# A change to a kernel

A Trainium2 kernel in raw Bass. Each change is traced through the code before it is run; then its result is given, and at the end why.

## The inputs

From the reference program:

~~~python
kernel_name = 'mk_flamingo_gated_d1_seqx_r4_5f0d0f'
~~~

The reference program's inputs, by name, type and shape:

~~~text
x: float32 [32, 112, 256]
ctx_1024: float32 [32, 375, 256]
fside_Bx16_0: float32 [32, 16]
g_xattn: float32 [1]
g_ffn: float32 [1]
L0_xattn_ln1_w: float32 [256]
L0_xattn_ln1_b: float32 [256]
L0_xattn_ln2_w: float32 [256]
L0_xattn_ln2_b: float32 [256]
L0_xattn_Wq: float32 [256, 1024]
L0_xattn_Wkv: float32 [256, 2048]
L0_xattn_Wout: float32 [1024, 256]
L0_ffn_w1: float32 [1024, 256]
L0_ffn_b1: float32 [1024]
L0_ffn_w2: float32 [256, 1024]
L0_ffn_b2: float32 [256]
~~~

## The kernel

This version passes the check below. Parts that the changes do not touch are left out, as marked.

~~~python
import concourse.bass as bass
from concourse import mybir
F32 = mybir.dt.float32
F16 = mybir.dt.float16
ALU = mybir.AluOpType
ACT = mybir.ActivationFunctionType
X = mybir.AxisListType.X
B, SQ, D = 32, 112, 256
SK, H, DH = 375, 16, 64
INNER = H * DH
FF = 1024
P = 128
KC = D // P
IC = INNER // P
TT, TP = 3, SK // 3
HALF = 512
QPAD = 128
EPS = 1e-5
W_SCALE = 64.0
ROUND = 1.5 * 2 ** 23
QMAX = 127.0
PAIRS = H // 2
SLOTS = PAIRS
JOBS = [
    (0, "V01", 0), (0, "V02", 0), (0, "O0", -1),
    (1, "K0", 1), (1, "V10", 0), (1, "K1", 1),
    (2, "XT", -2), (2, "Q1", 0), (2, "K2", 1), (2, "ZX", 1),
    (3, "F0", -2), (3, "V11", 0), (3, "K3", 1), (3, "O1", -1),
    (4, "F1", -2), (4, "K4", 1), (4, "V12", 0), (4, "HT", -3),
    (5, "WO", -1), (5, "F2", -3),
    (6, "K5", 1), (6, "K6", 1), (6, "Q0", 1),
    (7, "K7", 1), (7, "V00", 1), (7, "Z0", 2), (7, "Z1", 2),
]
WORK_BANKS = 3
assert len(JOBS) % WORK_BANKS == 0
USES = len(JOBS) // WORK_BANKS
INDEX = {name: n for n, (_, name, _) in enumerate(JOBS)}
FIRST, LAST = -2, B + 2
LOOP = (4, B - 3)
def bank_of(name):
    return INDEX[name] % WORK_BANKS
def alive(batch):
    return not isinstance(batch, int) or 0 <= batch < B
def is_first(it, n):
    return isinstance(it, int) and it == n
def uses_until(it, name):
    if not isinstance(it, int):
        return (it - LOOP[0]) * USES + uses_until(LOOP[0], name)
    j = INDEX[name]
    n = sum(alive(t + off) for t in range(FIRST, it) for m, (_, _, off) in enumerate(JOBS)
            if m % WORK_BANKS == j % WORK_BANKS)
    return n + sum(alive(it + JOBS[m][2]) for m in range(j % WORK_BANKS, j + 1, WORK_BANKS))
def iterations(eng, body, between=None):
    for it in range(FIRST, LOOP[0]):
        body(it)
        if between:
            between(it)
    with eng.Fori(LOOP[0], LOOP[1]) as it:
        body(it)
    for it in range(LOOP[1], LAST + 1):
        body(it)
def build(nc, x, ctx, fside, g_x, g_f, ln1w, ln1b, ln2w, ln2b, wq, wkv, wout, w1, b1, w2, b2, out):
    from contextlib import ExitStack
    with ExitStack() as st:
        def sb(name, shape, dt=F32):
            return st.enter_context(nc.sbuf_tensor(name, shape, dt))
        def sem(name):
            return st.enter_context(nc.semaphore(name))
        stage = sb("stage", [P, 12 * INNER])
        wkv_f = stage[:, 0:4 * INNER].rearrange("p (k n) -> p k n", k=KC)
        wq_f = stage[:, 4 * INNER:6 * INNER].rearrange("p (k n) -> p k n", k=KC)
        wout_f = stage[:, 6 * INNER:8 * INNER].rearrange("p (k n) -> p k n", k=IC)
        w1_f = stage[:, 8 * INNER:10 * INNER].rearrange("p (k n) -> p k n", k=KC)
        w2_f = stage[:, 10 * INNER:12 * INNER].rearrange("p (k n) -> p k n", k=FF // P)
        x1_b2 = stage[0:SQ, 0:B * D]
        wkv_h, wkv_l = sb("wkv_h", [P, KC, 2 * INNER], F16), sb("wkv_l", [P, KC, 2 * INNER], F16)
        wq_h, wq_l = sb("wq_h", [P, KC, INNER], F16), sb("wq_l", [P, KC, INNER], F16)
        wout_h, wout_l = sb("wout_h", [P, IC, D], F16), sb("wout_l", [P, IC, D], F16)
        w1_t, w2_t = sb("w1_t", [P, KC, FF], F16), sb("w2_t", [P, FF // P, D], F16)
        ident, ident_h = sb("ident", [P, P]), sb("ident_h", [P, P], F16)
        ones, minus_half, round_col = sb("ones", [P, P]), sb("minus_half", [P, 4]), sb("round_col", [P, 1])
        lnw1, lnb1, lnw2, lnb2 = (sb(n, [P, KC]) for n in ("lnw1", "lnb1", "lnw2", "lnb2"))
        side, side_mul, side_add = (sb(n, [P, B, IC]) for n in ("side", "side_mul", "side_add"))
        gates, tanh_x, tanh_f = sb("gates", [P, 2]), sb("tanh_x", [P, 1]), sb("tanh_f", [P, 1])
        tanh_xs = sb("tanh_xs", [P, 1])
        b1_row, b2_row = sb("b1_row", [SQ, FF]), sb("b2_row", [SQ, D])
        w_abs, w_mean, w_inv = sb("w_abs", [P, 2]), sb("w_mean", [P, 2]), sb("w_inv", [P, 2])
        ctx_in, ctx_n = sb("ctx_in", [TP, TT, D]), sb("ctx_n", [TP, TT, D])
        x_in, x_n = sb("x_in", [SQ, D]), sb("x_n", [SQ, D])
        ctx_bn, ctx_mv, ctx_ve, ctx_rs = sb("ctx_bn", [TP, TT, 6]), sb("ctx_mv", [TP, TT, 2]), sb("ctx_ve", [TP, TT]), sb("ctx_rs", [TP, TT])
        x_bn, x_mv, x_ve, x_rs = sb("x_bn", [SQ, 6]), sb("x_mv", [SQ, 2]), sb("x_ve", [SQ, 1]), sb("x_rs", [SQ, 1])
        zf, zxf = sb("zf", [P, KC, SK]), sb("zxf", [P, KC, SQ])
# ... lines 93 to 96 left out
        k_h, k_l = sb("k_h", [P, IC, SK], F16), sb("k_l", [P, IC, SK], F16)
        v_h, v_l = sb("v_h", [TP, TT, INNER], F16), sb("v_l", [TP, TT, INNER], F16)
        q_f = sb("q_f", [P, IC, SQ])
        q_h, q_l = sb("q_h", [P, IC, SQ], F16), sb("q_l", [P, IC, SQ], F16)
        neg_max, row_sum, row_inv = sb("neg_max", [SQ, 2]), sb("row_sum", [SQ, H]), sb("row_inv", [SQ, H])
        prob = sb("prob", [SQ, 2, 2, SK])
        pt_h, pt_l = sb("pt_h", [TP, 2, 2, TT, QPAD], F16), sb("pt_l", [TP, 2, 2, TT, QPAD], F16)
        attn = sb("attn", [SQ, INNER])
        ot_h, ot_l = sb("ot_h", [P, IC, SQ], F16), sb("ot_l", [P, IC, SQ], F16)
        x_res, x1 = sb("x_res", [SQ, D]), sb("x1", [SQ, D])
        x1_bn, x1_mv, x1_ve, x1_c = sb("x1_bn", [SQ, 6]), sb("x1_mv", [SQ, 2]), sb("x1_ve", [SQ, 1]), sb("x1_c", [SQ, 1])
        xc, xr, xq = sb("xc", [SQ, D]), sb("xr", [SQ, D]), sb("xq", [SQ, D], F16)
        amax1, clip1, inv1, qs1, deq1 = (sb(n, [SQ, 1]) for n in ("amax1", "clip1", "inv1", "qs1", "deq1"))
        xqt = sb("xqt", [P, KC, SQ], F16)
        hid, hid_g, hid_r = sb("hid", [SQ, FF]), sb("hid_g", [SQ, FF]), sb("hid_r", [SQ, FF])
        hid_q = sb("hid_q", [SQ, FF], F16)
        ssq, inv_ff, eps_col, g_ms, g_ve, g_rs = (sb(n, [SQ, 1]) for n in ("ssq", "inv_ff", "eps_col", "g_ms", "g_ve", "g_rs"))
        amax2, clip2, inv2, qs2, deq2, deq2t = (sb(n, [SQ, 1]) for n in ("amax2", "clip2", "inv2", "qs2", "deq2", "deq2t"))
        hqt = sb("hqt", [P, FF // P, SQ], F16)
        y = sb("y", [SQ, D])
        ps_s = st.enter_context(nc.psum_tensor("ps_s", [P, 2, HALF], F32))
        ps_t = st.enter_context(nc.psum_tensor("ps_t", [P, 2, HALF], F32))
        ps_o = st.enter_context(nc.psum_tensor("ps_o", [P, HALF], F32))
        work = st.enter_context(nc.psum_tensor("work", [P, WORK_BANKS, HALF], F32))
        wk_in, wv_in, wq_in, wout_in, w1_in, w2_in, small_in = (sem(n) for n in ("wk_in", "wv_in", "wq_in", "wout_in", "w1_in", "w2_in", "small_in"))
        ctx_loaded, x_loaded, res_loaded, y_stored = (sem(n) for n in ("ctx_loaded", "x_loaded", "res_loaded", "y_stored"))
        consts_ready, gates_ready, side_ready, abs_ready, abs_summed, mean_ready = (sem(n) for n in (
            "consts_ready", "gates_ready", "side_ready", "abs_ready", "abs_summed", "mean_ready"))
        hi_split, lo_split, tern_rounded, tern_ready = (sem(n) for n in ("hi_split", "lo_split", "tern_rounded", "tern_ready"))
        full = [sem(f"full{b}") for b in range(WORK_BANKS)]
        evacuated = [sem(f"evacuated{b}") for b in range(WORK_BANKS)]
        hi_done = sem("hi_done")
        ctx_stats, ctx_rstd, ctx_normed, z_hi, z_ready, z_copied = (sem(n) for n in (
            "ctx_stats", "ctx_rstd", "ctx_normed", "z_hi", "z_ready", "z_copied"))
        zx_hi = sem("zx_hi")
        zx_ready, quant2_ready, scaled2 = sem("zx_ready"), sem("quant2_ready"), sem("scaled2")
        x1_stats, x1_rms, x1_b2_ready, xq_ready, gelu_done, hid_sq, scaled, quant_ready, g_rms, hq_ready = (sem(n) for n in (
            "x1_stats", "x1_rms", "x1_b2_ready", "xq_ready", "gelu_done", "hid_sq", "scaled", "quant_ready", "g_rms", "hq_ready"))
        scored, max_ready, exp_done, turned, pt_hi, pt_lo, pv_done = (sem(n) for n in (
            "scored", "max_ready", "exp_done", "turned", "pt_hi", "pt_lo", "pv_done"))
        o_normed, q_hi, q_ready = sem("o_normed"), sem("q_hi"), sem("q_ready")
        HI_JOBS = [n for _, n, _ in JOBS if n[0] in "VK" or n in ("O0", "O1")]
        def hi_until(it, name):
            if not isinstance(it, int):
                return (it - LOOP[0]) * len(HI_JOBS) + hi_until(LOOP[0], name)
            off = {n: o for _, n, o in JOBS}
            n = sum(alive(t + off[m]) for t in range(FIRST, it) for m in HI_JOBS)
            return n + sum(alive(it + off[m]) for m in HI_JOBS[:HI_JOBS.index(name) + 1])
        block = st.enter_context(nc.Block())
        @block.sync
        def _(sp):
            def load_ctx(b):
                sp.dma_start(ctx_in[:], ctx[b].rearrange("(t p) d -> p t d", p=TP)).then_inc(ctx_loaded, 16)
            def load_x(b):
                sp.dma_start(x_in[:], x[b]).then_inc(x_loaded, 16)
            load_ctx(0)
            load_x(0)
            wkv_v = wkv.rearrange("(k p) n -> p k n", p=P)
            sp.dma_start(wkv_f[:, :, 0:INNER], wkv_v[:, :, 0:INNER]).then_inc(wk_in, 16)
            for dst, src in ((lnw1, ln1w), (lnb1, ln1b), (lnw2, ln2w), (lnb2, ln2b)):
                sp.dma_start(dst[:], src).then_inc(small_in, 16)
            sp.dma_start(gates[:, 0:1], g_x.partition_broadcast(P)).then_inc(small_in, 16)
            sp.dma_start(gates[:, 1:2], g_f.partition_broadcast(P)).then_inc(small_in, 16)
            for r in range(2):
                sp.dma_start(side[DH * r:DH * (r + 1)].rearrange("p b c -> p (b c)"),
                             fside[r:r + 1, :].partition_broadcast(DH)).then_inc(small_in, 16)
            sp.dma_start(b1_row[:], b1.partition_broadcast(SQ)).then_inc(small_in, 16)
            sp.dma_start(b2_row[:], b2.partition_broadcast(SQ)).then_inc(small_in, 16)
            sp.dma_start(wq_f, wq.rearrange("(k p) n -> p k n", p=P)).then_inc(wq_in, 16)
            sp.dma_start(wkv_f[:, :, INNER:2 * INNER], wkv_v[:, :, INNER:2 * INNER]).then_inc(wv_in, 16)
            sp.dma_start(wout_f, wout.rearrange("(k p) n -> p k n", p=P)).then_inc(wout_in, 16)
            sp.dma_start(w1_f, w1.rearrange("(k p) n -> p k n", p=P)).then_inc(w1_in, 16)
            sp.dma_start(w2_f, w2.rearrange("(k p) n -> p k n", p=P)).then_inc(w2_in, 16)
            def body(it):
                if alive(it - 1):
                    if not isinstance(it, int) or it > 1:
                        sp.wait_ge(x1_b2_ready, it - 1)
                    sp.dma_start(x_res[:], x[it - 1]).then_inc(res_loaded, 16)
                if alive(it + 3):
                    sp.wait_ge(ctx_normed, it + 3)
                    load_ctx(it + 3)
                    load_x(it + 3)
                if alive(it + 1):
                    if alive(it):
                        sp.wait_ge(evacuated[bank_of("V12")], uses_until(it, "V12"))
                    else:
                        sp.wait_ge(z_ready, it + 2)
                    sp.dma_start(zv_flat[:], z_flat[:]).then_inc(z_copied, 16)
                if alive(it - 3):
                    sp.wait_ge(evacuated[bank_of("F2")], uses_until(it, "F2"))
                    sp.dma_start(out[it - 3], y[:]).then_inc(y_stored, 16)
            iterations(sp, body)
            sp.wait_ge(y_stored, 16 * B)
        @block.gpsimd
        def _(pool):
            g = nc.gpsimd
            g.memset(minus_half[:], -0.5)
            g.memset(ones[:], 1.0)
            g.memset(inv_ff[:], 1.0 / FF)
            g.memset(eps_col[:], EPS)
            g.memset(round_col[:], ROUND)
            g.memset(ident[:], 0.0)
            g.memset(ident_h[:], 0.0)
            pool.drain()
            for t in (ident, ident_h):
                g.affine_select(out=t[:], in_=t[:], compare_op=ALU.not_equal, fill=1.0, base=0,
                                pattern=[[-1, P]], channel_multiplier=1)
            g.memset(pt_h[:], 0.0)
            g.memset(pt_l[:], 0.0).then_inc(consts_ready, 1)
            pool.drain()
            pool.wait_ge(small_in, 16 * 10)
            f = DH ** -0.5
            g.tensor_scalar(side_mul[:], side[:], f / W_SCALE, f / W_SCALE, ALU.mult, ALU.add)
            g.tensor_scalar(side_add[:], side[:], f, 0.0, ALU.mult, ALU.add)
            pool.wait_ge(gates_ready, 1)
            g.tensor_scalar(tanh_xs[:], tanh_x[:], 1.0 / W_SCALE, 0.0, ALU.mult, ALU.add)
            g.tensor_scalar(b2_row[:], b2_row[:], tanh_f[0:SQ, :], 0.0, ALU.mult, ALU.add).then_inc(side_ready, 1)
            def q_lo(b, h):
                c = slice(4 * h, 4 * h + 4)
                pool.wait_ge(q_hi, 2 * b + 1 + h)
                g.tensor_tensor(q_l[:, c, :], q_f[:, c, :], q_h[:, c, :], ALU.subtract).then_inc(q_ready, 1)
            def body(it):
                if alive(it - 3):
                    pool.drain()
                    pool.wait_ge(hid_sq, it - 2)
                    g.tensor_tensor(g_ms[:], ssq[:], inv_ff[:], ALU.mult)
                    pool.drain()
                    g.tensor_tensor(g_ve[:], g_ms[:], eps_col[:], ALU.add)
                    pool.drain()
                    g.tensor_tensor(g_rs[:], g_ve[:], minus_half[0:SQ, 0:1], ALU.pow).then_inc(g_rms, 1)
                if alive(it):
                    q_lo(it, 1)
                if alive(it + 1):
                    pool.wait_ge(zx_hi, it + 2)
                    g.tensor_tensor(zx[:, 1], zxf[:], zx[:, 0], ALU.subtract).then_inc(zx_ready, 1)
                if alive(it + 2):
                    pool.wait_ge(ctx_stats, it + 3)
                    g.tensor_tensor(ctx_rs[:], ctx_ve[:], minus_half[0:TP, 0:TT], ALU.pow)
                    g.tensor_tensor(x_rs[:], x_ve[:], minus_half[0:SQ, 0:1], ALU.pow).then_inc(ctx_rstd, 1)
                if alive(it - 1):
                    pool.wait_ge(x1_stats, it)
                    g.tensor_tensor(x1_c[:], x1_ve[:], minus_half[0:SQ, 0:1], ALU.pow).then_inc(x1_rms, 1)
                    g.tensor_tensor(x1_b2[:, bass.ds((it - 1) * D, D)], x1[:], b2_row[:], ALU.add).then_inc(x1_b2_ready, 1)
                if alive(it + 1):
                    q_lo(it + 1, 0)
                if alive(it + 2):
                    pool.wait_ge(z_hi, it + 3)
                    g.tensor_tensor(z[:, 1], zf[:], z[:, 0], ALU.subtract).then_inc(z_ready, 1)
            iterations(pool, body)
        @block.scalar
        def _(act):
            a = nc.scalar
            def split_hi(loaded, w, hi_part):
                act.wait_ge(loaded, 16)
                a.activation(hi_part, w, ACT.Identity, scale=W_SCALE).then_inc(hi_split, 1)
            split_hi(wk_in, wkv_f[:, :, 0:INNER], wkv_h[:, :, 0:INNER])
            act.wait_ge(small_in, 16 * 10)
            a.activation(tanh_x[:], gates[:, 0:1], ACT.Tanh)
            a.activation(tanh_f[:], gates[:, 1:2], ACT.Tanh).then_inc(gates_ready, 1)
            def setup(it):
                if it == -2:
                    split_hi(wq_in, wq_f, wq_h[:])
                    split_hi(wv_in, wkv_f[:, :, INNER:2 * INNER], wkv_h[:, :, INNER:2 * INNER])
            def hi(it, name, dst, src):
                b = bank_of(name)
                act.wait_ge(full[b], uses_until(it, name))
                a.activation(dst, src, ACT.Identity, scale=1.0 / W_SCALE if name[0] in "VK" else 1.0).then_inc(hi_done, 1)
            def job(it, name, b):
                bank = bank_of(name)
                if name[0] == "V":
                    half, t = int(name[1]), int(name[2])
                    hi(it, name, v_h[:, t, half * HALF:(half + 1) * HALF], work[0:TP, bank, :])
                if name[0] == "K":
                    hi(it, name, k_h[:, int(name[1]), :], work[:, bank, 0:SK])
                if name[0] == "O":
                    c = 4 * int(name[1])
                    hi(it, name, ot_h[:, c:c + 4, :], work[:, bank, 0:4 * SQ].rearrange("p (c q) -> p c q", c=4))
                if name[0] == "Q":
                    act.wait_ge(full[bank], uses_until(it, name))
                    for m in range(4):
                        c = 4 * int(name[1]) + m
                        mul, add = (t[:].rearrange("p b c -> p (b c)")[:, bass.ds(b * IC + c, 1)] for t in (side_mul, side_add))
                        i = a.activation(q_f[:, c, :], work[:, bank, m * SQ:(m + 1) * SQ], ACT.Identity, bias=add, scale=mul)
                    i.then_inc(evacuated[bank], 1)
                if name in ("Z0", "Z1"):
                    c = int(name[1])
                    act.wait_ge(full[bank], uses_until(it, name))
                    a.activation(zf[:, c, :], work[:, bank, 0:SK], ACT.Identity, bias=lnb1[:, c:c + 1],
                                 scale=lnw1[:, c:c + 1]).then_inc(evacuated[bank], 1)
                if name == "ZX":
                    act.wait_ge(full[bank], uses_until(it, name))
                    for c in range(KC):
                        i = a.activation(zxf[:, c, :], work[:, bank, c * SQ:(c + 1) * SQ], ACT.Identity, bias=lnb2[:, c:c + 1],
                                         scale=lnw2[:, c:c + 1])
                    i.then_inc(evacuated[bank], 1)
            def turn_hi(b, p):
                act.wait_ge(turned, b * PAIRS + p + 1)
                if p >= 2 or not isinstance(b, int) or b > 0:
                    act.wait_ge(pv_done, b * PAIRS + p - 1)
                a.activation(pt_h[:, p % 2, :, :, 0:SQ], ps_t[0:TP, :, 0:TT * SQ].rearrange("p h (t q) -> p h t q", t=TT),
                             ACT.Identity).then_inc(pt_hi, 1)
            def before_pair(it, s):
                if is_first(it, -1) and s == 3:
                    split_hi(wout_in, wout_f, wout_h[:])
                if is_first(it, 0) and s in (1, 2):
                    w = (w1_f, w2_f)[s - 1]
                    act.wait_ge(mean_ready, 1)
                    a.activation(w, w, ACT.Identity, bias=round_col[:], scale=w_inv[:, s - 1:s]).then_inc(tern_rounded, 1)
                if s == 0 and alive(it - 3):
                    a.activation(hid[:], hid_g[:], ACT.Square, accum_out=ssq[:]).then_inc(hid_sq, 1)
                if s == 1 and alive(it - 2):
                    act.wait_ge(quant_ready, it - 1)
                    a.activation(xr[:], xc[:], ACT.Identity, bias=round_col[0:SQ, :], scale=qs1[:]).then_inc(scaled, 1)
                if s == 3 and alive(it - 3):
                    act.wait_ge(quant2_ready, it - 2)
                    a.activation(hid_r[:], hid_g[:], ACT.Identity, bias=round_col[0:SQ, :],
                                 scale=qs2[:]).then_inc(scaled2, 1)
                if s == 5 and alive(it - 2):
                    act.wait_ge(evacuated[bank_of("F1")], uses_until(it, "F1"))
                    a.activation(hid_g[:], hid[:], ACT.Gelu).then_inc(gelu_done, 1)
            def body(it):
                act.drain()
                for s in range(SLOTS):
                    before_pair(it, s)
                    if s == 0 and alive(it - 1):
                        turn_hi(it - 1, PAIRS - 1)
                    if s > 0 and alive(it):
                        turn_hi(it, s - 1)
                    if alive(it):
                        act.wait_ge(max_ready, it * PAIRS + s + 1)
                        for h in range(2):
                            e = a.activation(prob[:, s % 2, h, :], ps_s[0:SQ, h, 0:SK], ACT.Exp, bias=neg_max[:, h:h + 1],
                                             accum_out=row_sum[:, 2 * s + h:2 * s + h + 1])
                        e.then_inc(exp_done, 1)
                    for slot, name, off in JOBS:
                        if slot == s and alive(it + off):
                            job(it, name, it + off)
            iterations(act, body, setup)
        @block.vector
        def _(dve):
            v = nc.vector
            def split_lo(n, w, hi_part, lo_part):
                dve.wait_ge(hi_split, n)
                for k in range(w.shape[1]):
                    i = v.scalar_tensor_tensor(out=lo_part[:, k, :], in0=w[:, k, :], scalar=W_SCALE, in1=hi_part[:, k, :],
                                               op0=ALU.mult, op1=ALU.subtract)
                i.then_inc(lo_split, 1)
            def setup(it):
                if it == -2:
                    split_lo(1, wkv_f[:, :, 0:INNER], wkv_h[:, :, 0:INNER], wkv_l[:, :, 0:INNER])
                    dve.wait_ge(small_in, 16 * 10)
                    dve.wait_ge(side_ready, 1)
            def prepare_weights(it, s):
                if is_first(it, -1):
                    if s == 1:
                        split_lo(2, wq_f, wq_h, wq_l)
                    if s == 3:
                        split_lo(3, wkv_f[:, :, INNER:2 * INNER], wkv_h[:, :, INNER:2 * INNER], wkv_l[:, :, INNER:2 * INNER])
                    if s in (4, 5):
                        dve.wait_ge((w1_in, w2_in)[s - 4], 16)
                        v.tensor_reduce(w_abs[:, s - 4:s - 3], (w1_f, w2_f)[s - 4].rearrange("p a b -> p (a b)"), X, ALU.add,
                                        apply_absolute_value=True).then_inc(abs_ready, 1)
                    if s == 6:
                        split_lo(4, wout_f.rearrange("p (a k) n -> p a (k n)", a=2), wout_h[:].rearrange("p (a k) n -> p a (k n)", a=2),
                                 wout_l[:].rearrange("p (a k) n -> p a (k n)", a=2))
                if is_first(it, 0):
                    if s == 0:
                        dve.wait_ge(abs_summed, 1)
                        v.tensor_scalar(w_mean[:], ps_o[:, 0:2], 1.0 / (FF * D), 1e-5, ALU.mult, ALU.max)
                        dve.drain()
                        v.reciprocal(w_inv[:], w_mean[:]).then_inc(mean_ready, 1)
                    if s in (2, 4):
                        w = (w1_f, w2_f)[s // 2 - 1]
                        dve.wait_ge(tern_rounded, s // 2)
                        v.tensor_scalar(w, w, ROUND, 1.0, ALU.subtract, ALU.min)
                    if s in (3, 6):
                        v.tensor_scalar((w1_t, w2_t)[s // 3 - 1][:], (w1_f, w2_f)[s // 3 - 1], -1.0, None,
                                        ALU.max).then_inc(tern_ready, 1)
            def evac_done(ins, name):
                ins.then_inc(evacuated[bank_of(name)], 1)
            def lo(it, name, dst, src, hi_part):
                dve.wait_ge(hi_done, hi_until(it, name))
                evac_done(v.scalar_tensor_tensor(out=dst, in0=src, scalar=1.0 / W_SCALE if name[0] in "VK" else 1.0,
                                                 in1=hi_part, op0=ALU.mult, op1=ALU.subtract), name)
            def turn_lo(b, p):
                dve.wait_ge(pt_hi, b * PAIRS + p + 1)
                v.tensor_tensor(pt_l[:, p % 2, :, :, 0:SQ], ps_t[0:TP, :, 0:TT * SQ].rearrange("p h (t q) -> p h t q", t=TT),
                                pt_h[:, p % 2, :, :, 0:SQ], ALU.subtract).then_inc(pt_lo, 1)
            def invert_sums(b, half):
                n = H // 2
                dve.wait_ge(exp_done, b * PAIRS + 4 * (half + 1))
                v.reciprocal(row_inv[:, n * half:n * (half + 1)], row_sum[:, n * half:n * (half + 1)])
            def normalise_heads(b, half):
                n = H // 2
                dve.drain()
                dve.wait_ge(pv_done, b * PAIRS + 4 * (half + 1))
                v.tensor_tensor(attn[:, half * HALF:(half + 1) * HALF].rearrange("p (h d) -> p h d", h=n),
                                ps_o[0:SQ, :].rearrange("p (h d) -> p h d", h=n),
                                row_inv[:, n * half:n * (half + 1)].unsqueeze(2).broadcast_to([SQ, n, DH]),
                                ALU.mult).then_inc(o_normed, 1)
            def job(it, name, b):
                bank = bank_of(name)
# ... lines 399 to 453 left out
            def bn_ctx(b, tiles):
                if tiles[0] == 0:
                    dve.wait_ge(ctx_loaded, 16 * (b + 1))
                for t in tiles:
                    v.bn_stats(ctx_bn[:, t, :], ctx_in[:, t, :])
            def bn_x(b):
                dve.wait_ge(x_loaded, 16 * (b + 1))
                v.bn_stats(x_bn[:], x_in[:])
            def layernorm_stats(b):
                for t in range(TT):
                    v.bn_aggr(ctx_mv[:, t, :], ctx_bn[:, t, :])
                v.bn_aggr(x_mv[:], x_bn[:])
                dve.drain()
                v.tensor_scalar(ctx_ve[:], ctx_mv[:, :, 1], EPS, None, ALU.add)
                v.tensor_scalar(x_ve[:], x_mv[:, 1:2], 1.0 + EPS, EPS * EPS, ALU.mult, ALU.add).then_inc(ctx_stats, 1)
            def layernorm_apply(b):
                dve.wait_ge(ctx_rstd, b + 1)
                for t in range(TT):
                    v.tensor_scalar(ctx_n[:, t, :], ctx_in[:, t, :], ctx_mv[:, t, 0:1], ctx_rs[:, t:t + 1],
                                    ALU.subtract, ALU.mult)
                v.tensor_scalar(x_n[:], x_in[:], x_mv[:, 0:1], x_rs[:], ALU.subtract, ALU.mult).then_inc(ctx_normed, 1)
            def x1_statistics(b):
                v.bn_stats(x1_bn[:], x1[:])
                dve.drain()
                v.bn_aggr(x1_mv[:], x1_bn[:])
                dve.drain()
                v.tensor_scalar(x1_ve[:], x1_mv[:, 1:2], 1.0 + EPS, EPS * EPS, ALU.mult, ALU.add).then_inc(x1_stats, 1)
                v.tensor_scalar(xc[:], x1[:], x1_mv[:, 0:1], None, ALU.subtract)
                dve.drain()
                v.tensor_reduce(amax1[:], xc[:], X, ALU.max, apply_absolute_value=True)
            def hidden_max(b):
                dve.wait_ge(gelu_done, b + 1)
                v.tensor_reduce(amax2[:], hid_g[:], X, ALU.max, apply_absolute_value=True)
            def scales(rms_ready, b, amax, rms, clip, inv, qs, deq, n):
                dve.wait_ge(rms_ready, b + 1)
                v.tensor_scalar(clip[:], amax[:], rms[:], 1e-5, ALU.mult, ALU.max)
                dve.drain()
                v.reciprocal(inv[:], clip[:])
                v.tensor_scalar(deq[:], clip[:], 1.0 / QMAX, w_mean[0:SQ, n:n + 1], ALU.mult, ALU.mult)
                dve.drain()
                if n:
                    v.tensor_scalar(deq2t[:], deq2[:], tanh_f[0:SQ, :], None, ALU.mult)
                i = v.scalar_tensor_tensor(out=qs[:], in0=inv[:], scalar=QMAX, in1=rms[:], op0=ALU.mult, op1=ALU.mult)
                i.then_inc(quant2_ready if n else quant_ready, 1)
            def clip_x1(b):
                dve.wait_ge(scaled, b + 1)
                v.tensor_scalar(xq[:], xr[:], ROUND, QMAX, ALU.subtract, ALU.min).then_inc(xq_ready, 1)
            def clip_hidden(b):
                dve.wait_ge(scaled2, b + 1)
                v.tensor_scalar(hid_q[:], hid_r[:], ROUND, QMAX, ALU.subtract, ALU.min).then_inc(hq_ready, 1)
            def before_jobs(it, s):
                prepare_weights(it, s)
                if alive(it + 2):
                    if s == 0:
                        bn_ctx(it + 2, (0, 1))
                    if s == 5:
                        layernorm_apply(it + 2)
                if s == 6 and alive(it - 1):
                    x1_statistics(it - 1)
            def after_first_job(it, s):
# ... lines 514 to 525 left out
                if s == 7 and alive(it - 2):
                    hidden_max(it - 2)
            def body(it):
                for s in range(SLOTS):
                    dve.drain()
                    if alive(it):
                        dve.wait_ge(scored, it * PAIRS + s + 1)
                        v.tensor_reduce(neg_max[:], ps_s[0:SQ, :, 0:SK], X, ALU.max, negate=True).then_inc(max_ready, 1)
                    if s == 1 and alive(it - 1):
                        invert_sums(it - 1, 1)
                    if s == 5 and alive(it):
                        invert_sums(it, 0)
                    if s == 0 and alive(it - 1):
                        turn_lo(it - 1, PAIRS - 1)
                    if s > 0 and alive(it):
                        turn_lo(it, s - 1)
                    if s == 1 and alive(it - 1):
                        normalise_heads(it - 1, 1)
                    if s == 5 and alive(it):
                        normalise_heads(it, 0)
                    before_jobs(it, s)
                    slot_jobs = [(name, off) for slot, name, off in JOBS if slot == s]
                    for n, (name, off) in enumerate(slot_jobs):
                        if alive(it + off):
                            job(it, name, it + off)
                        if n == 0:
                            after_first_job(it, s)
                    if s == 7 and alive(it - 1):
                        scales(x1_rms, it - 1, amax1, x1_c, clip1, inv1, qs1, deq1, 0)
            iterations(dve, body, setup)
        @block.tensor
        def _(pe):
            t_ = nc.tensor
            def three(dst, pairs):
                for n, (sh, sl, mh, ml) in enumerate(pairs):
                    t_.matmul(dst, sh, mh, start=(n == 0), stop=False)
                    t_.matmul(dst, sh, ml, start=False, stop=False)
                    i = t_.matmul(dst, sl, mh, start=False, stop=(n == len(pairs) - 1))
                return i
            def results(it, names, but=None):
                last = {bank_of(n): n for n in sorted(names, key=INDEX.get)}
                for bank, n in last.items():
                    if bank != but:
                        pe.wait_ge(evacuated[bank], uses_until(it, n))
            def turn(b, p):
                pe.wait_ge(exp_done, b * PAIRS + p + 1)
                if p > 0 or not isinstance(b, int) or b > 0:
                    pe.wait_ge(pt_lo, b * PAIRS + p)
                for h in range(2):
                    for t in range(TT):
                        i = t_.transpose(ps_t[0:TP, h, t * SQ:(t + 1) * SQ], prob[:, p % 2, h, t * TP:(t + 1) * TP], ident[0:SQ, 0:SQ])
                i.then_inc(turned, 1)
            def score(b, p):
                if p > 0 or not isinstance(b, int) or b > 0:
                    pe.wait_ge(exp_done, b * PAIRS + p)
                results(b - 1, [f"K{p}"])
                if p % 4 == 0:
                    pe.wait_ge(q_ready, 2 * b + 1 + p // 4)
                rows = [slice(DH * h, DH * (h + 1)) for h in range(2)]
                for n, (q, k) in enumerate(((q_h, k_h), (q_h, k_l), (q_l, k_h))):
                    for h, r in enumerate(rows):
                        i = t_.matmul(ps_s[0:SQ, h, 0:SK], q[r, p, :], k[r, p, :], start=(n == 0), stop=(n == 2))
                i.then_inc(scored, 1)
            def apply(b, p):
                pe.wait_ge(pt_lo, b * PAIRS + p + 1)
                if p % 4 == 0:
                    if p > 0 or not isinstance(b, int) or b > 0:
                        pe.wait_ge(o_normed, 2 * b + p // 4)
                    if p == 0:
                        results(b - 1, ["V00"])
# ... lines 596 to 603 left out
            def job(it, name, b):
# ... lines 605 to 608 left out
                if not isinstance(n, int) or n > 1:
                    pe.wait_ge(evacuated[bank], n - 1)
                if name[0] == "K":
                    if name == "K0":
                        pe.wait_ge(z_ready, b + 1)
                    c = slice(int(name[1]) * P, (int(name[1]) + 1) * P)
                    i = three(w[:, 0:SK], [(wkv_h[:, k, c], wkv_l[:, k, c], z[:, 0, k, :], z[:, 1, k, :]) for k in range(KC)])
                if name[0] == "V":
                    src = z if name == "V00" else zv
                    if name == "V01":
                        pe.wait_ge(z_copied, 16 * (b + 1))
                    half, t = int(name[1]), int(name[2])
                    c = slice(INNER + half * HALF, INNER + (half + 1) * HALF)
                    r = slice(t * TP, (t + 1) * TP)
                    i = three(w[0:TP, :], [(src[:, 0, k, r], src[:, 1, k, r], wkv_h[:, k, c], wkv_l[:, k, c]) for k in range(KC)])
                if name[0] == "Q":
                    pe.wait_ge(zx_ready, b + 1)
                    for m in range(4):
                        c0 = 4 * int(name[1]) + m
# ... lines 628 to 630 left out
                if name in ("Z0", "Z1"):
                    if name == "Z0":
                        pe.wait_ge(ctx_normed, b + 1)
                    c = int(name[1])
                    for t in range(TT):
                        i = t_.transpose(w[:, t * TP:(t + 1) * TP], ctx_n[:, t, c * P:(c + 1) * P], ident[0:TP, 0:TP])
                if name == "ZX":
                    for c in range(KC):
                        i = t_.transpose(w[:, c * SQ:(c + 1) * SQ], x_n[:, c * P:(c + 1) * P], ident[0:SQ, 0:SQ])
                if name in ("O0", "O1"):
                    pe.wait_ge(o_normed, 2 * b + 1 + int(name[1]))
                    for m in range(4):
                        c = 4 * int(name[1]) + m
                        i = t_.transpose(w[:, m * SQ:(m + 1) * SQ], attn[:, c * P:(c + 1) * P], ident[0:SQ, 0:SQ])
                if name == "WO":
                    results(it - 1, ["O0"], bank)
                    results(it, ["O1"], bank)
                    i = three(w[0:SQ, 0:D], [(ot_h[:, c, :], ot_l[:, c, :], wout_h[:, c, :], wout_l[:, c, :]) for c in range(IC)])
                if name == "XT":
                    pe.wait_ge(xq_ready, b + 1)
                    for c in range(KC):
                        i = t_.transpose(wh[:, c * SQ:(c + 1) * SQ], xq[:, c * P:(c + 1) * P], ident_h[0:SQ, 0:SQ])
                if name in ("F0", "F1"):
                    results(it, ["XT"], bank)
                    c = slice(int(name[1]) * HALF, (int(name[1]) + 1) * HALF)
                    for k in range(KC):
                        i = t_.matmul(w[0:SQ, :], xqt[:, k, :], w1_t[:, k, c], start=(k == 0), stop=(k == KC - 1))
                if name == "HT":
                    pe.wait_ge(hq_ready, b + 1)
                    for c in range(FF // P):
                        i = t_.transpose(wh[:, c * SQ:(c + 1) * SQ], hid_q[:, c * P:(c + 1) * P], ident_h[0:SQ, 0:SQ])
                if name == "F2":
                    results(it, ["HT"], bank)
                    for c in range(FF // P):
                        i = t_.matmul(w[0:SQ, 0:D], hqt[:, c, :], w2_t[:, c, :], start=(c == 0), stop=(c == FF // P - 1))
                i.then_inc(full[bank], 1)
            def setup(it):
                if it == -2:
                    pe.wait_ge(lo_split, 1)
                if it == -1:
                    pe.wait_ge(abs_ready, 2)
                    t_.matmul(ps_o[:, 0:2], ones[:], w_abs[:], start=True, stop=True).then_inc(abs_summed, 1)
                if it == 0:
                    pe.wait_ge(lo_split, 4)
                    pe.wait_ge(tern_ready, 2)
            def body(it):
                for s in range(SLOTS):
                    if s < 2 and alive(it - 1):
                        apply(it - 1, PAIRS - 2 + s)
                    if s >= 2 and alive(it):
                        apply(it, s - 2)
                    if alive(it):
                        score(it, s)
                    if s == 0 and alive(it - 1):
                        turn(it - 1, PAIRS - 1)
                    if s > 0 and alive(it):
                        turn(it, s - 1)
                    if is_first(it, -1) and s == 6:
                        pe.wait_ge(lo_split, 3)
                    for slot, name, off in JOBS:
                        if slot == s and alive(it + off):
                            job(it, name, it + off)
            pe.wait_ge(consts_ready, 1)
            iterations(pe, body, setup)
def kernel(**inputs):
    import numpy as np
    import concourse.bacc as bacc
    from concourse.bass_utils import run_bass_kernel_spmd
    def cols(a):
        return np.ascontiguousarray(np.asarray(a).reshape(KC, P).T)
    i = {k: np.asarray(v) for k, v in inputs.items()}
    laid = {
# ... lines 703 to 713 left out
    for name, a in laid.items():
        a = np.ascontiguousarray(a)
        arrays[f"in_{name}"] = a
        args.append(nc.dram_tensor(f"in_{name}", a.shape, mybir.dt.from_np(a.dtype), kind="ExternalInput").ap())
    args.append(nc.dram_tensor("out_0", (B, SQ, D), F32, kind="ExternalOutput").ap())
# ... lines 719 to 722 left out
~~~

## The check

Each version is built for the chip and then run in the instruction-level simulator with its race detector on. The run must end, and the outputs must be finite and agree with the reference within bounds. A version can fail by a data race, a semaphore race, a deadlock, NaN or inf, wrong values, a read of memory that it has not written, or a refusal by the build. The simulator fills memory that was never written with NaN and refuses most reads of bytes that still belong to an earlier tile. The race detector takes semaphore waits and drains, with what follows from them, as order. Queue order serves between TensorE's matmuls and transposes, except in the row-tile case below; on another engine it does not order a compute instruction's write after an earlier compute instruction's read, whatever the distance. It also counts as data races, when nothing orders them, two engines on one PSUM bank and 32-partition quadrant, reads included; two matmuls from different row tiles of one tiling mode into one bank and quadrant; and two Pool instructions in which different Q7 cores both read or both write the same 16 partitions, the cores being counted from each operand's start partition. A wait on an engine's compute instruction covers its earlier compute instructions. Most reads of SBUF or PSUM bytes last written under another tensor's name are refused, padding included.

## Change 1, to the kernel above

~~~diff
--- before.py
+++ after.py
@@ -29,7 +29,7 @@
     (4, "F1", -2), (4, "K4", 1), (4, "V12", 0), (4, "HT", -3),
     (5, "WO", -1), (5, "F2", -3),
     (6, "K5", 1), (6, "K6", 1), (6, "Q0", 1),
-    (7, "K7", 1), (7, "V00", 1), (7, "Z0", 2), (7, "Z1", 2),
+    (7, "Z0", 2), (7, "K7", 1), (7, "V00", 1), (7, "Z1", 2),
 ]
 WORK_BANKS = 3
 assert len(JOBS) % WORK_BANKS == 0
@@ -118,7 +118,7 @@
         ps_t = st.enter_context(nc.psum_tensor("ps_t", [P, 2, HALF], F32))
         ps_o = st.enter_context(nc.psum_tensor("ps_o", [P, HALF], F32))
         work = st.enter_context(nc.psum_tensor("work", [P, WORK_BANKS, HALF], F32))
-        wk_in, wv_in, wq_in, wout_in, w1_in, w2_in, small_in = (sem(n) for n in ("wk_in", "wv_in", "wq_in", "wout_in", "w1_in", "w2_in", "small_in"))
+        wk_in, wv_in, wq_in, wout_in, w1_in, w2_in, ln_in, small_in = (sem(n) for n in ("wk_in", "wv_in", "wq_in", "wout_in", "w1_in", "w2_in", "ln_in", "small_in"))
         ctx_loaded, x_loaded, res_loaded, y_stored = (sem(n) for n in ("ctx_loaded", "x_loaded", "res_loaded", "y_stored"))
         consts_ready, gates_ready, side_ready, abs_ready, abs_summed, mean_ready = (sem(n) for n in (
             "consts_ready", "gates_ready", "side_ready", "abs_ready", "abs_summed", "mean_ready"))
@@ -151,10 +151,10 @@
                 sp.dma_start(x_in[:], x[b]).then_inc(x_loaded, 16)
             load_ctx(0)
             load_x(0)
+            for dst, src in ((lnw1, ln1w), (lnb1, ln1b), (lnw2, ln2w), (lnb2, ln2b)):
+                sp.dma_start(dst[:], src).then_inc(ln_in, 16)
             wkv_v = wkv.rearrange("(k p) n -> p k n", p=P)
             sp.dma_start(wkv_f[:, :, 0:INNER], wkv_v[:, :, 0:INNER]).then_inc(wk_in, 16)
-            for dst, src in ((lnw1, ln1w), (lnb1, ln1b), (lnw2, ln2w), (lnb2, ln2b)):
-                sp.dma_start(dst[:], src).then_inc(small_in, 16)
             sp.dma_start(gates[:, 0:1], g_x.partition_broadcast(P)).then_inc(small_in, 16)
             sp.dma_start(gates[:, 1:2], g_f.partition_broadcast(P)).then_inc(small_in, 16)
             for r in range(2):
@@ -164,9 +164,11 @@
             sp.dma_start(b2_row[:], b2.partition_broadcast(SQ)).then_inc(small_in, 16)
             sp.dma_start(wq_f, wq.rearrange("(k p) n -> p k n", p=P)).then_inc(wq_in, 16)
             sp.dma_start(wkv_f[:, :, INNER:2 * INNER], wkv_v[:, :, INNER:2 * INNER]).then_inc(wv_in, 16)
-            sp.dma_start(wout_f, wout.rearrange("(k p) n -> p k n", p=P)).then_inc(wout_in, 16)
-            sp.dma_start(w1_f, w1.rearrange("(k p) n -> p k n", p=P)).then_inc(w1_in, 16)
-            sp.dma_start(w2_f, w2.rearrange("(k p) n -> p k n", p=P)).then_inc(w2_in, 16)
+            def setup(it):
+                if it == -2:
+                    sp.dma_start(wout_f, wout.rearrange("(k p) n -> p k n", p=P)).then_inc(wout_in, 16)
+                    sp.dma_start(w1_f, w1.rearrange("(k p) n -> p k n", p=P)).then_inc(w1_in, 16)
+                    sp.dma_start(w2_f, w2.rearrange("(k p) n -> p k n", p=P)).then_inc(w2_in, 16)
             def body(it):
                 if alive(it - 1):
                     if not isinstance(it, int) or it > 1:
@@ -185,7 +187,7 @@
                 if alive(it - 3):
                     sp.wait_ge(evacuated[bank_of("F2")], uses_until(it, "F2"))
                     sp.dma_start(out[it - 3], y[:]).then_inc(y_stored, 16)
-            iterations(sp, body)
+            iterations(sp, body, setup)
             sp.wait_ge(y_stored, 16 * B)
         @block.gpsimd
         def _(pool):
@@ -204,13 +206,16 @@
             g.memset(pt_h[:], 0.0)
             g.memset(pt_l[:], 0.0).then_inc(consts_ready, 1)
             pool.drain()
-            pool.wait_ge(small_in, 16 * 10)
-            f = DH ** -0.5
-            g.tensor_scalar(side_mul[:], side[:], f / W_SCALE, f / W_SCALE, ALU.mult, ALU.add)
-            g.tensor_scalar(side_add[:], side[:], f, 0.0, ALU.mult, ALU.add)
-            pool.wait_ge(gates_ready, 1)
-            g.tensor_scalar(tanh_xs[:], tanh_x[:], 1.0 / W_SCALE, 0.0, ALU.mult, ALU.add)
-            g.tensor_scalar(b2_row[:], b2_row[:], tanh_f[0:SQ, :], 0.0, ALU.mult, ALU.add).then_inc(side_ready, 1)
+            def setup(it):
+                if it != -2:
+                    return
+                pool.wait_ge(small_in, 16 * 6)
+                f = DH ** -0.5
+                g.tensor_scalar(side_mul[:], side[:], f / W_SCALE, f / W_SCALE, ALU.mult, ALU.add)
+                g.tensor_scalar(side_add[:], side[:], f, 0.0, ALU.mult, ALU.add)
+                pool.wait_ge(gates_ready, 1)
+                g.tensor_scalar(tanh_xs[:], tanh_x[:], 1.0 / W_SCALE, 0.0, ALU.mult, ALU.add)
+                g.tensor_scalar(b2_row[:], b2_row[:], tanh_f[0:SQ, :], 0.0, ALU.mult, ALU.add).then_inc(side_ready, 1)
             def q_lo(b, h):
                 c = slice(4 * h, 4 * h + 4)
                 pool.wait_ge(q_hi, 2 * b + 1 + h)
@@ -242,7 +247,7 @@
                 if alive(it + 2):
                     pool.wait_ge(z_hi, it + 3)
                     g.tensor_tensor(z[:, 1], zf[:], z[:, 0], ALU.subtract).then_inc(z_ready, 1)
-            iterations(pool, body)
+            iterations(pool, body, setup)
         @block.scalar
         def _(act):
             a = nc.scalar
@@ -250,12 +255,13 @@
                 act.wait_ge(loaded, 16)
                 a.activation(hi_part, w, ACT.Identity, scale=W_SCALE).then_inc(hi_split, 1)
             split_hi(wk_in, wkv_f[:, :, 0:INNER], wkv_h[:, :, 0:INNER])
-            act.wait_ge(small_in, 16 * 10)
-            a.activation(tanh_x[:], gates[:, 0:1], ACT.Tanh)
-            a.activation(tanh_f[:], gates[:, 1:2], ACT.Tanh).then_inc(gates_ready, 1)
+            act.wait_ge(ln_in, 16 * 4)
             def setup(it):
                 if it == -2:
                     split_hi(wq_in, wq_f, wq_h[:])
+                    act.wait_ge(small_in, 16 * 6)
+                    a.activation(tanh_x[:], gates[:, 0:1], ACT.Tanh)
+                    a.activation(tanh_f[:], gates[:, 1:2], ACT.Tanh).then_inc(gates_ready, 1)
                     split_hi(wv_in, wkv_f[:, :, INNER:2 * INNER], wkv_h[:, :, INNER:2 * INNER])
             def hi(it, name, dst, src):
                 b = bank_of(name)
@@ -296,9 +302,9 @@
                 a.activation(pt_h[:, p % 2, :, :, 0:SQ], ps_t[0:TP, :, 0:TT * SQ].rearrange("p h (t q) -> p h t q", t=TT),
                              ACT.Identity).then_inc(pt_hi, 1)
             def before_pair(it, s):
-                if is_first(it, -1) and s == 3:
+                if is_first(it, 0) and s == 3:
                     split_hi(wout_in, wout_f, wout_h[:])
-                if is_first(it, 0) and s in (1, 2):
+                if is_first(it, 1) and s in (1, 2):
                     w = (w1_f, w2_f)[s - 1]
                     act.wait_ge(mean_ready, 1)
                     a.activation(w, w, ACT.Identity, bias=round_col[:], scale=w_inv[:, s - 1:s]).then_inc(tern_rounded, 1)
@@ -343,35 +349,33 @@
                 i.then_inc(lo_split, 1)
             def setup(it):
                 if it == -2:
+                    dve.wait_ge(side_ready, 1)
+                if it == 0:
+                    dve.wait_ge(abs_summed, 1)
+                    v.tensor_scalar(w_mean[:], ps_t[:, 0, TT * SQ:TT * SQ + 2], 1.0 / (FF * D), 1e-5, ALU.mult, ALU.max)
+                    dve.drain()
+                    v.reciprocal(w_inv[:], w_mean[:]).then_inc(mean_ready, 1)
+            def prepare_weights(it, s):
+                if is_first(it, -2) and s == 6:
                     split_lo(1, wkv_f[:, :, 0:INNER], wkv_h[:, :, 0:INNER], wkv_l[:, :, 0:INNER])
-                    dve.wait_ge(small_in, 16 * 10)
-                    dve.wait_ge(side_ready, 1)
-            def prepare_weights(it, s):
-                if is_first(it, -1):
-                    if s == 1:
-                        split_lo(2, wq_f, wq_h, wq_l)
-                    if s == 3:
-                        split_lo(3, wkv_f[:, :, INNER:2 * INNER], wkv_h[:, :, INNER:2 * INNER], wkv_l[:, :, INNER:2 * INNER])
-                    if s in (4, 5):
-                        dve.wait_ge((w1_in, w2_in)[s - 4], 16)
-                        v.tensor_reduce(w_abs[:, s - 4:s - 3], (w1_f, w2_f)[s - 4].rearrange("p a b -> p (a b)"), X, ALU.add,
-                                        apply_absolute_value=True).then_inc(abs_ready, 1)
-                    if s == 6:
-                        split_lo(4, wout_f.rearrange("p (a k) n -> p a (k n)", a=2), wout_h[:].rearrange("p (a k) n -> p a (k n)", a=2),
-                                 wout_l[:].rearrange("p (a k) n -> p a (k n)", a=2))
-                if is_first(it, 0):
-                    if s == 0:
-                        dve.wait_ge(abs_summed, 1)
-                        v.tensor_scalar(w_mean[:], ps_o[:, 0:2], 1.0 / (FF * D), 1e-5, ALU.mult, ALU.max)
-                        dve.drain()
-                        v.reciprocal(w_inv[:], w_mean[:]).then_inc(mean_ready, 1)
-                    if s in (2, 4):
-                        w = (w1_f, w2_f)[s // 2 - 1]
-                        dve.wait_ge(tern_rounded, s // 2)
-                        v.tensor_scalar(w, w, ROUND, 1.0, ALU.subtract, ALU.min)
-                    if s in (3, 6):
-                        v.tensor_scalar((w1_t, w2_t)[s // 3 - 1][:], (w1_f, w2_f)[s // 3 - 1], -1.0, None,
-                                        ALU.max).then_inc(tern_ready, 1)
+                if is_first(it, -1) and s == 1:
+                    split_lo(2, wq_f, wq_h, wq_l)
+                if is_first(it, -1) and s == 3:
+                    split_lo(3, wkv_f[:, :, INNER:2 * INNER], wkv_h[:, :, INNER:2 * INNER], wkv_l[:, :, INNER:2 * INNER])
+                if is_first(it, 0) and s in (2, 3):
+                    dve.wait_ge((w1_in, w2_in)[s - 2], 16)
+                    v.tensor_reduce(w_abs[:, s - 2:s - 1], (w1_f, w2_f)[s - 2].rearrange("p a b -> p (a b)"), X, ALU.add,
+                                    apply_absolute_value=True).then_inc(abs_ready, 1)
+                if is_first(it, 0) and s == 6:
+                    split_lo(4, wout_f.rearrange("p (a k) n -> p a (k n)", a=2), wout_h[:].rearrange("p (a k) n -> p a (k n)", a=2),
+                             wout_l[:].rearrange("p (a k) n -> p a (k n)", a=2))
+                if is_first(it, 1) and s in (2, 4):
+                    w = (w1_f, w2_f)[s // 2 - 1]
+                    dve.wait_ge(tern_rounded, s // 2)
+                    v.tensor_scalar(w, w, ROUND, 1.0, ALU.subtract, ALU.min)
+                if is_first(it, 1) and s in (3, 6):
+                    v.tensor_scalar((w1_t, w2_t)[s // 3 - 1][:], (w1_f, w2_f)[s // 3 - 1], -1.0, None,
+                                    ALU.max).then_inc(tern_ready, 1)
             def evac_done(ins, name):
                 ins.then_inc(evacuated[bank_of(name)], 1)
             def lo(it, name, dst, src, hi_part):
@@ -667,11 +671,13 @@
             def setup(it):
                 if it == -2:
                     pe.wait_ge(lo_split, 1)
-                if it == -1:
-                    pe.wait_ge(abs_ready, 2)
-                    t_.matmul(ps_o[:, 0:2], ones[:], w_abs[:], start=True, stop=True).then_inc(abs_summed, 1)
                 if it == 0:
                     pe.wait_ge(lo_split, 4)
+                    pe.wait_ge(abs_ready, 2)
+                    pe.wait_ge(pt_lo, PAIRS - 1)
+                    t_.matmul(ps_t[:, 0, TT * SQ:TT * SQ + 2], ones[:], w_abs[:], start=True, stop=True).then_inc(abs_summed, 1)
+                    pe.wait_ge(mean_ready, 1)
+                if it == 1:
                     pe.wait_ge(tern_ready, 2)
             def body(it):
                 for s in range(SLOTS):
~~~

### Trace

Step 1. The hunks in order.
- JOBS slot 7 becomes Z0, K7, V00, Z1. This touches `bank_of`, `uses_until`, `full` and `evacuated`.
- A new semaphore `ln_in` carries the four layernorm DMAs, issued before wkv. `small_in` keeps six.
- SP's wout, w1 and w2 loads move to `setup(-2)`, which `iterations` calls after `body(-2)`.
- Pool's side_mul, side_add, tanh_xs and b2_row work moves to `setup(-2)`.
- ACT waits on `ln_in` up front; `small_in` and the tanhs sit between the wq and wv splits.
- ACT's wout split moves to iteration 0, and the ternary rounding to iteration 1.
- DVE: split_lo(1) moves to iteration -2 slot 6, the abs sums to 0 slots 2 and 3, split_lo(4) to 0 slot 6, w_mean and w_inv to `setup(0)`, the clips to iteration 1.
- PE: the abs-sum matmul moves to `setup(0)` and to `ps_t[:, 0, 336:338]`; `tern_ready` is awaited in `setup(1)`.

Step 2. Bank assignment. Slots 0 to 6 hold 3+3+4+4+4+2+3 = 23 jobs. Z0 is now 23 (bank 2), K7 24 (bank 0), V00 25 (bank 1), Z1 26 (bank 2). The total is still 27, so USES is 9. At it=-2 only Z0 and Z1 are alive, giving bank 2 the counts 1 and 2. PE's `pe.wait_ge(evacuated[bank], n - 1)` makes Z1 wait for ACT's evacuation of Z0, and ACT's Z0 job needs nothing later than Z0's `full`. In a middle trip K5 (20) precedes Z0 in bank 2, K6 precedes K7 in bank 0, and Q0 precedes V00 in bank 1. Increments on one bank's semaphore stay serial, because each fill waits for the preceding evacuation. `results(b - 1, ["K7"])` and `["V00"]` recompute bank and count.

Step 3. Does the early Z0 overwrite something K7 or V00 still reads? K7 and V00 read `z` of batch it+1. ACT's Z0 writes only `zf[:, 0, :]`. The previous reader of zf is Pool's `g.tensor_tensor(z[:, 1], zf[:], z[:, 0], ...)`, finished before `z_ready`, which PE awaited at K0 in slot 1, ahead of Z0. DVE's conversion of zf precedes it through `z_hi`. So zf is safe. The DVE write of `z[:, 0]` is in the omitted job lines. Pool expects one `z_hi` per batch (`it + 3`) and consumes both chunks, which fits a write at Z1, after DVE's lo of V00. A per-chunk write at Z0 would race with K7, but no printed line shows one.

Step 4. HI_JOBS keeps K7 before V00, so `hi_until` matches ACT's issue order. In after_first_job, `hidden_max` now follows Z0 in slot 7; it waits `gelu_done`, given in ACT slot 5. The rest of that function is omitted.

Step 5. Small inputs. gates 2 + side 2 + b1 + b2 = 6, so 96 is the full count; the layernorm loads are 4, so 64 is full. ACT reads lnw1 and lnb1 at it=-2 slot 7, after `act.wait_ge(ln_in, 16 * 4)`. DVE dropped its `small_in` wait, but side_ready follows Pool's `small_in` wait and its `gates_ready` wait. b1_row and tanh_f are therefore covered before any DVE use from iteration -1 on.

Step 6. Does ACT read side_mul before Pool writes it? The first Q0 is at it=-1 slot 6. PE waits `zx_ready` 1, which Pool gives in body(-1), after `setup(-2)`, and a wait covers Pool's earlier instructions. PE's `full` then releases ACT. Pool's later read of b2_row in iteration 1 waits `x1_stats`, which DVE gives after `side_ready`; closed.

Step 7. Start-up cycles. DVE body(-2) needs ctx_rstd from Pool body(-2), which no longer waits on small inputs; minus_half was written before a Pool drain. DVE slot 6 waits hi_split 1, issued first on ACT. PE slot 7 waits ctx_normed 1. ACT evacuates Z0 and Z1, DVE gives z_hi, and Pool reaches setup. ACT setup gives gates_ready, Pool gives side_ready, and DVE goes on. SP waits ctx_normed 1 and then issues wout, w1 and w2. No cycle appears.

Step 8. Weight splits. ACT's hi_split order is wk, wq, wv, wout, matching 1 to 4. K0 at it=-1 follows PE's `lo_split, 1`. Q0 and V00 follow `lo_split, 3` at slot 6. Split 4 is produced at it=0 slot 6 and awaited by PE after body(0); WO first runs at it=1. Stage aliasing: x1_b2 spans columns 0 to 8191 and wout_f starts at 6144, so the overlap begins with batch 24. The low columns belong to wkv_f, last read by split 3 in iteration -1. Both are long ordered before Pool's write through x1_stats.

Step 9. The new ps_t matmul. After body(0) the last turn is p=6. DVE's turn_lo(0,6) runs in its slot 7 and makes pt_lo 7; it waits pt_hi 7, so ACT's read is done too. PE's `pe.wait_ge(pt_lo, PAIRS - 1)` waits for exactly 7. The two columns, 336 and 337, lie inside the 512-column bank and beyond the transposes. The matmul writes all 128 partitions, so DVE's full read finds written data. Clearing the bank's has_written bits harms no open sum, since ps_t holds only finished transposes.

Step 10. Could PE's turn(0,7) collide with DVE's read of ps_t? PE holds at `pe.wait_ge(mean_ready, 1)`. That increment is on the reciprocal, after the read and a drain. ACT touches ps_t next only after turned 8. No bank conflict arises. For deadlock: DVE reaches `setup(0)` using only PE's body(0), gets abs_summed, then gives mean_ready.

Step 11. Ternary path. abs_ready reaches 2 in iteration 0 slots 2 and 3, after w1_in and w2_in. ACT's in-place round in iteration 1 follows mean_ready, hence DVE's abs reads. DVE subtracts in slots 2 and 4 after tern_rounded 1 and 2, and casts in slots 3 and 6 with slot drains between. PE's tern_ready 2 comes after body(1), and F0 first runs at it=2. `scales` first reads w_mean at it=1 slot 7, after `setup(0)`.

Step 12. Weighing. No printed line yields a race, a stall or a wrong count. The riskiest new access is the abs-sum in the shared ps_t bank, closed by the pt_lo 7 wait before it and the mean_ready wait after it. The remaining doubt is the omitted DVE code for Z0 and Z1, where an early write of z would be a data race. The forecast is a pass.

Verdict before the run: it passes the check (chance of passing: 83 in 100).

### Result

The version passed the check.

## Why change 1 passed

A near version failed with a data race:

~~~text
PsumBankConflict: PSUM bank conflict (core 0): PE WRITE(ps_t) and the earlier DVE READ(ps_t) both use PSUM bank 2, partitions 0-31, and nothing orders them: the earlier instruction is DVE instruction #97 and engine PE is only synchronized with DVE instructions through #96.
Prior Instruction I-1580 : DVE TensorTensor wait:S[pt_hi]>=7 out=[dt.float16@pt_l_set:[[1536, 125], [128, 6], [1, 112]]] in=[dt.float32@ps_t_set:[[1024, 125], [512, 2], [1, 336]], dt.float16@pt_h_set:[[1536, 125], [128, 6], [1, 112]]] op=AluOpType.subtract  update:S[pt_lo]++1
[cut]
~~~

From that version to this one:

~~~diff
--- before.py
+++ after.py
@@ -351,4 +351,9 @@
                 if it == -2:
                     dve.wait_ge(side_ready, 1)
+                if it == 0:
+                    dve.wait_ge(abs_summed, 1)
+                    v.tensor_scalar(w_mean[:], ps_t[:, 0, TT * SQ:TT * SQ + 2], 1.0 / (FF * D), 1e-5, ALU.mult, ALU.max)
+                    dve.drain()
+                    v.reciprocal(w_inv[:], w_mean[:]).then_inc(mean_ready, 1)
             def prepare_weights(it, s):
                 if is_first(it, -2) and s == 6:
@@ -365,9 +370,4 @@
                     split_lo(4, wout_f.rearrange("p (a k) n -> p a (k n)", a=2), wout_h[:].rearrange("p (a k) n -> p a (k n)", a=2),
                              wout_l[:].rearrange("p (a k) n -> p a (k n)", a=2))
-                if is_first(it, 1) and s == 0:
-                    dve.wait_ge(abs_summed, 1)
-                    v.tensor_scalar(w_mean[:], ps_t[:, 0, TT * SQ:TT * SQ + 2], 1.0 / (FF * D), 1e-5, ALU.mult, ALU.max)
-                    dve.drain()
-                    v.reciprocal(w_inv[:], w_mean[:]).then_inc(mean_ready, 1)
                 if is_first(it, 1) and s in (2, 4):
                     w = (w1_f, w2_f)[s // 2 - 1]
@@ -675,5 +675,7 @@
                     pe.wait_ge(lo_split, 4)
                     pe.wait_ge(abs_ready, 2)
+                    pe.wait_ge(pt_lo, PAIRS - 1)
                     t_.matmul(ps_t[:, 0, TT * SQ:TT * SQ + 2], ones[:], w_abs[:], start=True, stop=True).then_inc(abs_summed, 1)
+                    pe.wait_ge(mean_ready, 1)
                 if it == 1:
                     pe.wait_ge(tern_ready, 2)
~~~

The riskiest access is the abs-sum matmul in PE `setup(0)`, which writes columns 336 and 337 of a `ps_t` bank that turn work also uses. Separate columns do not help: the PSUM page and the checker both count two engines in one bank and quadrant as a conflict.

During body(0), PE's own waits reach only `pt_lo` 6, in `turn(0,6)` and `apply(0,5)`. DVE's `turn_lo(0,6)` waits `pt_hi` 7, reads `ps_t` and raises `pt_lo` to 7. `pe.wait_ge(pt_lo, PAIRS - 1)` waits for that 7, and through `pt_hi` it also covers ACT's read.

The near version lacks this wait. Its message names that read: DVE instruction #97, `wait:S[pt_hi]>=7`, update `pt_lo`, with PE synchronized only through #96.

The other side is closed by `pe.wait_ge(mean_ready, 1)`. DVE's read of the sums now stands in `setup(0)`, before `turn(0,7)` writes the bank again, and PE stays held until the reciprocal.

In the near version that read stood in iteration 1 slot 0, after `turn_lo(0,7)`. PE's `turn(1,0)` waits only `exp_done` 9 and `pt_lo` 8, which do not cover it, so a second conflict was likely there (not run).

On a chip. No chip run of this version is shown, and a pass in the simulator leaves that open.

The trace in hindsight. The forecast was right. Steps 9 and 10 decided it: the wait for `pt_lo` 7 before the matmul, and the hold on `mean_ready` before `turn(0,7)`. The near version's message confirms the need for the first; no printed run isolates the second.

Recounted: Z0 at 23 in bank 2, K7 at 24 in bank 0, V00 at 25 in bank 1, Z1 at 26 in bank 2; full counts 96 and 64; `wout_f` from column 6144, which is batch 24; `turned` 8 for `turn(0,7)`. 

Step 3 inferred from Pool's wait count that `z[:, 0]` is not written early, because DVE's job lines are left out; step 4 also met omitted lines. The pass settles both doubts for the checker, though not the exact placement of that write.

To carry over. When a matmul is moved into spare columns of a PSUM bank that other engines read, check by bank and quadrant that PE waits for the last earlier read, and that the read of the new result is ordered against PE's later writes to that bank.
